# A change to a kernel

A Trainium2 kernel in raw Bass. Each change is traced through the code before it is run; then its result is given, and at the end why.

## The inputs

The reference program's inputs, by name, type and shape:

~~~text
L0_attn_x: float32 [1, 2048, 128]
L0_attn_Wqkv: float32 [384, 128]
L0_attn_Wproj: float32 [128, 128]
L0_attn_bproj: float32 [128]
L0_ffn_ln1_w: float32 [128]
L0_ffn_ln1_b: float32 [128]
L0_ffn_ln2_w: float32 [128]
L0_ffn_ln2_b: float32 [128]
L0_ffn_conv_w: float32 [128, 1, 3]
L0_ffn_attn_w: float32 [128, 384]
L0_ffn_proj_w: float32 [128, 128]
L0_ffn_router_w: float32 [128, 4]
L0_ffn_expert_wv: float32 [4, 128, 1024]
L0_ffn_expert_proj: float32 [4, 512, 128]
L1_attn_w_in: float32 [256, 128]
L1_attn_b_in: float32 [256]
L1_attn_w_a: float32 [128, 1, 32]
L1_attn_b_a: float32 [128]
L1_attn_w_b: float32 [128, 1, 32]
L1_attn_b_b: float32 [128]
L1_attn_w_out: float32 [128, 256]
L1_attn_b_out: float32 [128]
L1_ffn_W_fc: float32 [512, 128]
L1_ffn_W_proj: float32 [128, 512]
L2_attn_Wq: float32 [128, 128]
L2_attn_Wk: float32 [128, 128]
L2_attn_Wv: float32 [128, 128]
L2_attn_Wm1: float32 [32, 128]
L2_attn_bm1: float32 [32]
L2_attn_Wm2: float32 [16, 32]
L2_attn_bm2: float32 [16]
L2_attn_Wproj: float32 [128, 128]
L2_attn_Wfc: float32 [512, 128]
L2_attn_Wcp: float32 [128, 512]
L2_ffn_W_r: float32 [128, 128]
L2_ffn_W_k: float32 [128, 128]
L2_ffn_W_v: float32 [128, 128]
L2_ffn_mu_r: float32 [128]
L2_ffn_mu_k: float32 [128]
L3_attn_W_Q: float32 [128, 128]
L3_attn_W_KV: float32 [128, 256]
L3_attn_W1: float32 [128, 128]
L3_attn_b1: float32 [128]
L3_attn_W2: float32 [128, 128]
L3_attn_b2: float32 [128]
L3_ffn_w1: float32 [128, 512]
L3_ffn_b1: float32 [512]
L3_ffn_w2: float32 [512, 128]
L3_ffn_b2: float32 [128]
~~~

## The kernel

This version passes the check below. Parts that the changes do not touch are left out, as marked.

~~~python
from contextlib import ExitStack
import numpy as np
import concourse.bass as bass
from concourse import mybir
F32 = mybir.dt.float32
BF16 = mybir.dt.bfloat16
I32 = mybir.dt.int32
ALU = mybir.AluOpType
ACT = mybir.ActivationFunctionType
AX = mybir.AxisListType
P = 128
T = 2048
NT = T // P
TB = 4
BL = TB * P
NB = T // BL
H = 16
D = P // H
EPS = 1e-5
FF = 512
FC = FF // P
# ... lines 22 to 24 left out
PACK = [
# ... lines 26 to 35 left out
    ("f_w1", FF), ("f_b1", FC), ("f_w2", FC * P),
# ... lines 37 to 47 left out
class Chain:
    def __init__(self, eng, sem, base=0):
        self.eng, self.sem, self.base, self.n = eng, sem, base, 0
# ... lines 51 to 53 left out
    def wait(self):
        self.eng.wait_ge(self.sem, self.base + self.n)
def alone(eng, M):
    eng.sem_inc(M.s_alone, 1)
class Scratch:
    def __init__(self, nc, ctx, layer):
        self.nc, self.ctx, self.layer, self.sems = nc, ctx, layer, []
        ctx.callback(self.clear)
    def clear(self):
        if self.sems:
            self.nc.clear_and_free_semaphores(self.sems)
            self.nc.all_engine_barrier()
    def sb(self, name, shape, dt=F32):
        return self.ctx.enter_context(self.nc.sbuf_tensor(f"{self.layer}_{name}", shape, dt))
    def ps(self, name, shape, dt=F32):
        return self.ctx.enter_context(self.nc.psum_tensor(f"{self.layer}_{name}", shape, dt))
    def sem(self, name):
        self.sems.append(self.nc.alloc_semaphore(f"{self.layer}_{name}"))
        return self.sems[-1]
def norm_stats(dve, M, own, src, st, mv, eps=EPS):
    for j in range(TB):
        own(dve.bn_stats(st[:, j, :], src(j)))
    own.wait()
    dve.memset(M.spare[:, 0:1], 0.0)
    for j in range(TB):
        own(dve.bn_aggr(mv[:, j, :], st[:, j, :]))
    own.wait()
    return own(dve.tensor_scalar(mv[:, :, 1], mv[:, :, 1], eps, None, ALU.add))
def norm_apply(dve, own, src, mv, rstd, dst):
# ... lines 83 to 89 stand in the diff
        self.out = S.sb(name + "_out", [P, TB, P])
        self.var = S.sem(name + "_var_ready")
# ... lines 92 to 98 stand in the diff
        dve.wait_ge(self.inv, i + 1)
        norm_apply(dve, own, src, self.mv, self.rstd, self.out)
        own.wait()
    def dve(self, dve, M, own, src, i):
        self.stats(dve, M, own, src)
        self.apply(dve, own, src, i)
    def pool(self, pool, M, i):
        pool.wait_ge(self.var, i + 1)
        pool.tensor_tensor(self.rstd[:, :], self.mv[:, :, 1], M.mhalf[:, 0:TB], ALU.pow).then_inc(self.inv, 1)
def turn(pe, M, dst, src):
    for j in range(TB):
        last = pe.transpose(dst[:, j * P:(j + 1) * P], src[:, j, :], M.eye)
    return last
class Front:
    def __init__(self, S, pad=0, hT=None):
        self.norm = Norm(S, "front")
        self.pad = pad
        self.hT = hT if hT is not None else S.sb("hT", [P, pad + BL])
        self.bank = S.ps("front_bank", [P, BL])
        self.turned = S.sem("front_turned")
        self.ready = S.sem("front_ready")
    def stats(self, dve, M, own, i):
        self.norm.stats(dve, M, own, lambda j: M.X[:, i * TB + j, :])
    def apply(self, dve, M, own, i, after=None):
        if after is not None:
            dve.wait_ge(self.turned, after)
        self.norm.apply(dve, own, lambda j: M.X[:, i * TB + j, :], i)
        dve.sem_inc(self.norm.done, 1)
    def dve(self, dve, M, own, i):
        self.stats(dve, M, own, i)
        self.apply(dve, M, own, i)
    def pool(self, pool, M, i):
        self.norm.pool(pool, M, i)
    def pe(self, pe, M, i):
        pe.wait_ge(self.norm.done, i + 1)
        turn(pe, M, self.bank, self.norm.out).then_inc(self.turned, 1)
    def act(self, act, i, dst=None):
        act.wait_ge(self.turned, i + 1)
# ... lines 137 to 144 stand in the diff
        self.norm.stats(dve, M, own, y)
    def apply(self, dve, M, own, y, i):
        self.norm.apply(dve, own, y, i)
        own(dve.tensor_tensor(M.X[:, bass.ts(i, TB), :], M.X[:, bass.ts(i, TB), :], self.norm.out[:, :, :], ALU.add))
        own.wait()
        dve.sem_inc(self.norm.done, 1)
    def dve(self, dve, M, own, y, i):
        self.stats(dve, M, own, y, i)
        self.apply(dve, M, own, y, i)
    def pool(self, pool, M, i):
        self.norm.pool(pool, M, i)
def blocks(eng, body, last=NB):
# ... lines 157 to 167 stand in the diff
    ctx = M.ctx
    M.W = ctx.enter_context(nc.sbuf_tensor("weights", [P, NW], F32))
    M.X = ctx.enter_context(nc.sbuf_tensor("x", [P, NT, P], F32))
    M.rows = ctx.enter_context(nc.sbuf_tensor("rows", [1, len(ROWS) * P], F32))
    M.ones = ctx.enter_context(nc.sbuf_tensor("ones", [1, P], F32))
    M.eyeb = ctx.enter_context(nc.sbuf_tensor("eyeb", [P, P], BF16))
    M.mhalf = ctx.enter_context(nc.sbuf_tensor("mhalf", [P, NT], F32))
    M.causal = ctx.enter_context(nc.sbuf_tensor("causal", [P, P], BF16))
    M.spare = ctx.enter_context(nc.sbuf_tensor("spare", [P, 1], F32))
    M.s_first = ctx.enter_context(nc.semaphore("first_loads"))
    M.s_rest = ctx.enter_context(nc.semaphore("other_loads"))
    M.s_alone = ctx.enter_context(nc.semaphore("waits_passed"))
    s_const = ctx.enter_context(nc.semaphore("constants"))
    M.w = lambda name, a=0, n=None: M.W[:, AT[name][0] + a:AT[name][0] + (AT[name][1] if n is None else a + n)]
    M.row = lambda name: M.rows[0:1, ROWS.index(name) * P:(ROWS.index(name) + 1) * P]
    M.eye = M.w("eye")
    cuts = [0, AT["m_ln1w"][0], AT["c_in"][0], AT["t_q"][0], NW]
    N_FIRST = 16 * 3
    M.N_REST = 16 * (2 + len(cuts) - 2)
# ... lines 187 to 212 left out
def head_mix(nc, M):
    with ExitStack() as ctx:
        S = Scratch(nc, ctx, "l0")
        front, tail = Front(S), Tail(S)
        qkvP = [S.ps(f"qkvP{k}", [P, 3 * P]) for k in range(2)]
        oP = S.ps("oP", [P, BL])
        yP = S.ps("yP", [P, TB, P])
# ... lines 220 to 238 left out
        PER = 59
        with nc.Block() as block:
# ... lines 241 to 244 left out
            def _(pe):
                def products(i, tiles):
                    for j in tiles:
                        if not (isinstance(i, int) and i * TB + j < 2):
                            pe.wait_ge(s_qkv, i * TB + j - 1)
                        pe.matmul(qkvP[j % 2][:, :], front.hT[:, j * P:(j + 1) * P], M.w("l0_qkv"),
# ... lines 251 to 255 left out
                def body(i, more):
# ... lines 257 to 262 left out
                    for j in range(TB):
                        pe.matmul(yP[:, j, :], oT[:, j * P:(j + 1) * P], M.w("l0_proj"), start=True, stop=False)
                        last = pe.matmul(yP[:, j, :], M.ones[0:1, :], M.row("l0_bproj"), start=False, stop=True)
                    last.then_inc(tail.y, 1)
# ... lines 267 to 269 left out
            def _(act):
                def evacuate(i, j):
# ... lines 272 to 274 left out
                    act.copy(qkv[:, j % 2, :], qkvP[j % 2][:, :]).then_inc(s_qkv, 1)
# ... lines 276 to 282 left out
                def body(i, more):
# ... lines 284 to 292 left out
                    act.copy(oT[:, :], oP[:, :]).then_inc(s_oT, 1)
# ... lines 294 to 296 left out
            def _(pool):
                def body(i, first, more):
                    for j in range(TB):
                        if j == 1 and not first:
                            tail.pool(pool, M, i - 1)
# ... lines 302 to 317 left out
                tail.pool(pool, M, NB - 1)
            @block.vector
            def _(dve):
                def scores(own, i, j):
# ... lines 322 to 333 left out
                    own(dve.tensor_tensor(s3, s3, mx[:, :].rearrange("p (h a) -> p h a", a=1).broadcast_to([P, H, H]), ALU.subtract))
# ... lines 335 to 348 left out
                y = lambda j: yP[:, j, :]
                def body(i, first, more, base):
                    own = Chain(dve, own_dve, base)
                    scores(own, i, 0)
                    if not first:
                        tail.stats(dve, M, own, y, i - 1)
                    scores(own, i, 1)
                    if not first:
                        tail.apply(dve, M, own, y, i - 1)
# ... lines 358 to 375 left out
                with dve.Fori(1, NB - 1) as i:
                    assert body(i, False, True, n + (i - 1) * PER) == PER
                n += (NB - 2) * PER
                n += body(NB - 1, False, False, n)
                tail.dve(dve, M, Chain(dve, own_dve, n), y, NB - 1)
GH = 4
# ... lines 382 to 389 left out
        S = Scratch(nc, ctx, "l1")
        M.U = S.sb("u", [P, NT, P])
# ... lines 392 to 404 left out
def rotary_qkv(nc, M):
    with ExitStack() as ctx:
        S = Scratch(nc, ctx, "l1a")
        outer, inner = Norm(S, "outer"), Norm(S, "inner")
        turnP = S.ps("turnP", [P, BL])
        qkvP = [S.ps(f"qkvP{k}", [P, 3 * P]) for k in range(2)]
        hT = S.sb("hT", [P, 2 + BL])
# ... lines 412 to 430 left out
        PER = 63
        with nc.Block() as block:
# ... lines 433 to 451 left out
            def _(act):
                def begin(i):
                    act.wait_ge(s_hist, i + 1)
                    act.wait_ge(s_turned, i + 1)
                    act.activation(hT[:, 2:2 + BL], turnP[:, :], ACT.Identity, scale=M.w("m_ln1w"), bias=M.w("m_ln1b")).then_inc(s_hT, 1)
                def body(i, first, more):
                    def slots(j):
# ... lines 459 to 461 left out
                        act.copy(k4[:, :, 0:3, :], p4)
                        act.copy(k4[:, :, 3:5, :], p4[:, :, 0:2, :])
                        act.copy(k4[:, :, 5:6, :], p4[:, :, 0:1, :]).then_inc(s_putk, 1)
                    for j in range(TB):
# ... lines 466 to 468 left out
                        act.copy(M.V[:, i * TB + j, :, :], qkvP[j % 2][:, 2 * P:3 * P].rearrange("p (h d) -> p h d", h=H))
                        act.copy(qk[:, j % 2, :], qkvP[j % 2][:, 0:2 * P]).then_inc(s_qk, 1)
# ... lines 471 to 518 left out
            def _(dve):
                x_tile = lambda i: lambda j: M.X[:, i * TB + j, :]
                outer_tile = lambda j: outer.out[:, j, :]
                def between(own, i):
                    outer.apply(dve, own, x_tile(i), i)
                    own(dve.tensor_copy(M.U[:, bass.ts(i, TB), :] if not isinstance(i, int) else M.U[:, i * TB:i * TB + TB, :], outer.out[:, :, :]))
                    inner.stats(dve, M, own, outer_tile)
                def finish(own, i, after=None):
                    if after is not None:
# ... lines 528 to 530 left out
                def tile(own, i, j, first):
# ... lines 532 to 541 left out
                    own(dve.tensor_tensor(r4[:, :, 0, :], t14[:, :, 0, :], t24[:, :, 0, :], ALU.subtract))
# ... lines 543 to 551 left out
                    own(dve.tensor_tensor(rot[:, 1, :], rot[:, 0, :], pj[:, 0, :], ALU.subtract))
# ... lines 553 to 555 left out
                    own(dve.tensor_tensor(pj[:, 2, :], rot[:, 1, :], pj[:, 1, :], ALU.subtract))
# ... lines 557 to 596 left out
def attention(nc, M):
# ... lines 598 to 645 left out
    with ExitStack() as ctx:
        S = Scratch(nc, ctx, "l1b")
        bank = [S.ps(f"ring{k}", [P, BL]) for k in range(RING)]
# ... lines 649 to 673 left out
        s_y = S.sem("o_normalised")
# ... lines 675 to 678 left out
        def tensor_step(pe, s, g, base):
            items = merged(firsts if s is not None else [], seconds if g is not None else [])
            banks, count = ring(items), {}
            k, n, u, e, f = 0, 0, 0, 0, 0
            def take(it):
                b, before = banks[it]
                if before is not None:
                    pe.wait_ge(s_max if before[0] == U_ else s_tfree, count[before])
# ... lines 687 to 690 left out
            for it in items:
                if it[0] == T_:
                    t = it[1]
                    tP = take(it)
                    for w in range(4):
                        src = (M.Ks if w < 2 else M.Qs)[:, t, bass.ds(s * GH + 2 * (w % 2), 2), :]
# ... lines 697 to 700 left out
                elif it[0] == Q_:
# ... lines 702 to 704 left out
                    for w in range(4):
                        src = M.Qs[:, 2 * it[1] + w % 2, bass.ds(g * GH + 2 * (w // 2), 2), :]
# ... lines 707 to 710 left out
                elif it[0] == U_:
                    _, t, h, c = it
                    if h == 0 and c == 0:
                        pe.wait_ge(s_tfree, count[(T_, t)])
# ... lines 715 to 724 left out
                elif it[0] == E_:
# ... lines 726 to 730 left out
                    if kt == 0 and p == 0:
                        pe.wait_ge(s_tfree, count[(Q_, 2 * qc + 1)])
# ... lines 733 to 763 left out
        def scalar_step(act, s, g, base):
# ... lines 765 to 767 left out
            for it in items:
# ... lines 769 to 797 left out
                elif it[0] == R_:
                    act.wait_ge(s_pv, g * NEX + e)
                    act.copy(OT[:, :], oP[:, :]).then_inc(s_oT, 1)
                elif it[0] == N_:
                    act.wait_ge(s_y, g * NB + n + 1)
                    act.wait_ge(s_tfull, base + k + 1)
                    tP = bank[banks[it][0]]
                    act.copy(OK[:, :, :, :], tP[:, :].rearrange("p (t h r) -> p t h r", t=TB, h=GH)).then_inc(s_tfree, 1)
                    k += 1
                    n += 1
        OWN = 6
        base_of = lambda s: TURNS_A + (s - 1) * (TURNS_A + TURNS_B)
        def vector_step(dve, s, g, base, ownbase):
# ... lines 811 to 815 left out
            def normalise(qc, turns, _):
# ... lines 817 to 819 left out
                dve.tensor_tensor(M.Y[:, TB * qc:TB * qc + TB, bass.ds(g * GH, GH), :], OK[:, :, :, 0:D],
                                  rec[:, :, :, :].broadcast_to([P, TB, GH, D]), ALU.mult).then_inc(s_y, 1)
# ... lines 822 to 837 left out
            if s is not None:
# ... lines 839 to 847 left out
                own(dve.tensor_tensor(nm[:, 1, :, :], nm[:, 0, :, :], slot(0), ALU.subtract))
# ... lines 849 to 851 left out
                own(dve.tensor_tensor(nm[:, 2, :, :], nm[:, 1, :, :], slot(1), ALU.subtract))
# ... lines 853 to 859 left out
        def pool_step(pool, s, g):
            if s is not None:
                if g is not None:
# ... lines 863 to 865 left out
        with nc.Block() as block:
# ... lines 867 to 881 left out
            def _(dve):
                dve.memset(mx[:, :, :, :], -3.0e38).then_inc(own_dve, 1)
                dve.sem_inc(s_y, 1)
                dve.wait_ge(own_dve, 1)
                n = 1 + vector_step(dve, 0, None, 0, 1)
                PER = OWN + NB
                with dve.Fori(1, NG) as s:
                    assert vector_step(dve, s, s - 1, base_of(s), n + (s - 1) * PER) == PER
                vector_step(dve, None, NG - 1, base_of(NG), n + (NG - 1) * PER)
# ... lines 891 to 901 left out
def project(nc, M):
    with ExitStack() as ctx:
        S = Scratch(nc, ctx, "l1c")
        tP = [S.ps(f"tP{k}", [P, BL]) for k in range(2)]
        yP = [S.ps(f"yP{k}", [P, TB, P]) for k in range(2)]
        hT = S.sb("headsT", [P, BL])
# ... lines 908 to 911 left out
        s_y = S.sem("product_in_psum")
        s_u = S.sem("u_updated")
        s_e = S.sem("expert_weights_loaded")
        with nc.Block() as block:
# ... lines 916 to 926 left out
            def _(pe):
                with pe.Fori(0, NB) as i:
# ... lines 929 to 931 left out
                    for j in range(TB):
                        last = pe.matmul(yP[0][:, j, :], hT[:, j * P:(j + 1) * P], M.w("m_proj"), start=True, stop=True)
                    last.then_inc(s_y, 1)
                    pe.wait_ge(s_u, i + 1)
            @block.scalar
            def _(act):
                with act.Fori(0, NB) as i:
                    act.wait_ge(s_t, i + 1)
                    act.copy(hT[:, :], tP[0][:, :]).then_inc(s_hT, 1)
            @block.vector
            def _(dve):
                with dve.Fori(0, NB) as i:
                    dve.wait_ge(s_y, i + 1)
                    u = M.U[:, bass.ts(i, TB), :]
                    dve.tensor_tensor(u, u, yP[0][:, :, :], ALU.add).then_inc(s_u, 1)
def experts(nc, M):
    with ExitStack() as ctx:
        S = Scratch(nc, ctx, "l1d")
        inner, tail = Norm(S, "inner"), Tail(S)
        turnP = S.ps("turnP", [P, BL])
        gP = [S.ps(f"gP{k}", [P, BL]) for k in range(2)]
        vP = [S.ps(f"vP{k}", [P, BL]) for k in range(2)]
        yP = [S.ps(f"yP{k}", [P, TB, P]) for k in range(2)]
        hT = S.sb("hT", [P, BL])
# ... lines 956 to 968 left out
        s_a = S.sem("act_ready")
        s_y = S.sem("expert_in_psum")
        s_acc = S.sem("expert_added")
        own_dve = S.sem("own_dve")
        N_FRONT = 13
        N_TAIL = 14
        PER = 26 + N_FRONT + N_TAIL
        wv = lambda n: M.E[:, n:n + P]
        u_tile = lambda i: lambda j: M.U[:, i * TB + j, :]
        with nc.Block() as block:
            @block.tensor
            def _(pe):
# ... lines 981 to 983 left out
                def logits(i):
                    pe.wait_ge(s_hT, i + 1)
                    for j in range(TB):
                        last = pe.matmul(turnP[:, j * NE:(j + 1) * NE], hT[:, j * P:(j + 1) * P], M.w("m_router"), start=True, stop=True)
                    last.then_inc(s_lg, 1)
                def body(i, more):
                    def down(e):
                        pe.wait_ge(s_a, (i * NE + e) * FC + FC)
                        if e >= 2:
                            pe.wait_ge(s_acc, i * NE + e - 1)
                        for j in range(TB):
                            for c in range(FC):
                                last = pe.matmul(yP[e % 2][:, j, :], a[:, e % 2, c, j * P:(j + 1) * P],
                                                 M.E[:, WV + (e * FC + c) * P:WV + (e * FC + c + 1) * P], start=(c == 0), stop=(c == FC - 1))
                        last.then_inc(s_y, 1)
                    for e in range(NE):
                        for c in range(FC):
                            n = e * FC + c
                            if n >= 2:
                                pe.wait_ge(s_a, i * NE * FC + n - 1)
                            pe.matmul(gP[n % 2][:, :], wv(e * 2 * FF + c * P), hT[:, :], start=True, stop=True)
                            pe.matmul(vP[n % 2][:, :], wv(e * 2 * FF + FF + c * P), hT[:, :], start=True, stop=True).then_inc(s_gP, 1)
# ... lines 1006 to 1012 left out
                    if more:
                        logits(i + 1)
                        pe.wait_ge(s_a, i * NE * FC + NE * FC)
# ... lines 1016 to 1020 left out
            def _(act):
                def begin(i):
                    act.wait_ge(s_turned, i + 1)
                    act.activation(hT[:, :], turnP[:, :], ACT.Identity, scale=M.w("m_ln2w"), bias=M.w("m_ln2b")).then_inc(s_hT, 1)
                def body(i, more):
                    for n in range(NE * FC):
                        act.wait_ge(s_gP, i * NE * FC + n + 1)
                        if n >= 2:
                            act.wait_ge(s_a, i * NE * FC + n - 1)
                        act.activation(sg[:, n % 2, :], gP[n % 2][:, :], ACT.Silu).then_inc(s_sg, 1)
                    if more:
                        begin(i + 1)
                        act.wait_ge(s_a, i * NE * FC + NE * FC)
# ... lines 1034 to 1036 left out
            def _(pool):
                inner.pool(pool, M, 0)
                inner.pool(pool, M, 1)
                with pool.Fori(1, NB - 1) as i:
                    tail.pool(pool, M, i - 1)
                    inner.pool(pool, M, i + 1)
                tail.pool(pool, M, NB - 2)
                tail.pool(pool, M, NB - 1)
            @block.vector
            def _(dve):
                def add(own, i, e):
                    dve.wait_ge(s_y, i * NE + e + 1)
                    for j in range(TB):
                        u = M.U[:, i * TB + j, :]
                        own(dve.scalar_tensor_tensor(u, yP[e % 2][:, j, :], pick[:, j, e:e + 1], u, ALU.mult, ALU.add))
                    own.wait()
                    dve.sem_inc(s_acc, 1)
                def routes(own, i):
# ... lines 1055 to 1065 left out
                    for e in range(1, NE):
                        own(dve.tensor_tensor(pick[:, :, e], hit[:, :, e], left[:, (e - 1) % 2, :], ALU.mult))
                        own.wait()
                        if e + 1 < NE:
                            own(dve.tensor_tensor(left[:, e % 2, :], left[:, (e - 1) % 2, :], pick[:, :, e], ALU.subtract))
                            own.wait()
                def body(i, first, more, base):
                    own = Chain(dve, own_dve, base)
                    for e in range(NE):
                        for c in range(FC):
                            n = e * FC + c
                            if e == 1 and c == 2 and not first:
                                tail.stats(dve, M, own, u_tile(i - 1), i - 1)
                            if e == 2 and c == 0 and not first:
                                tail.apply(dve, M, own, u_tile(i - 1), i - 1)
# ... lines 1081 to 1087 left out
                            if e >= 2 and c == 0:
                                dve.wait_ge(s_y, i * NE + e - 1)
                            dve.tensor_tensor(a[:, e % 2, c, :], sg[:, n % 2, :], vP[n % 2][:, :], ALU.mult).then_inc(s_a, 1)
# ... lines 1091 to 1095 left out
                    dve.sem_inc(tail.y, 1)
# ... lines 1097 to 1102 left out
                with dve.Fori(1, NB - 1) as i:
                    assert body(i, False, True, n + (i - 1) * PER) == PER
                n += (NB - 2) * PER
                n += body(NB - 1, False, False, n)
                tail.dve(dve, M, Chain(dve, own_dve, n), u_tile(NB - 1), NB - 1)
def long_conv(nc, M):
    G = 8
    PADW = CK - 4
    with ExitStack() as ctx:
        S = Scratch(nc, ctx, "l2")
        front, tail = Front(S, pad=3), Tail(S)
        zP = [S.ps(f"zP{k}", [P, BL]) for k in range(2)]
        cP = [S.ps(f"cP{k}", [P, BL]) for k in range(2)]
        yP = S.ps("yP", [P, TB, P])
# ... lines 1117 to 1134 left out
        FRONT = 13
        PER = 29
        with nc.Block() as block:
            @block.tensor
            def _(pe):
                pe.wait_ge(s_set, 5)
                front.pe(pe, M, 0)
                def body(i, more):
                    pe.wait_ge(front.ready, i + 1)
                    for n in range(G):
                        if n >= 2:
                            pe.wait_ge(s_z, i * G + n - 1)
                        for a in range(4):
                            last = pe.matmul(zP[n % 2][32 * a:32 * a + 32, :], M.w("c_in", 32 * n, 32),
                                             front.hT[:, 3 - a:3 - a + BL], start=True, stop=True)
# ... lines 1150 to 1161 left out
                    for j in range(TB):
                        for half in range(2):
                            pe.matmul(yP[:, j, :], ga[:, half, j * P:(j + 1) * P], M.w("c_out", half * P, P),
                                      start=(half == 0), stop=False)
                        last = pe.matmul(yP[:, j, :], M.ones[0:1, :], M.row("c_bout"), start=False, stop=True)
                    last.then_inc(tail.y, 1)
                blocks(pe, body)
            @block.scalar
            def _(act):
# ... lines 1171 to 1174 left out
                def body(i, more):
                    for n in range(G):
                        act.wait_ge(s_zP, i * G + n + 1)
                        act.activation(z[:, n, PADW:PADW + BL], zP[n % 2][:, :], ACT.Identity,
                                       bias=M.w("c_inb", n, 1)).then_inc(s_z, 1)
                    for half in range(2):
                        act.wait_ge(s_cP, i * 2 + half + 1)
                        act.activation(th[:, half, :], cP[half][:, :], ACT.Tanh, scale=0.5, bias=hb[:, half:half + 1]).then_inc(s_th, 1)
# ... lines 1183 to 1188 left out
            def _(pool):
                pool.memset(z[:, :, 0:PADW], 0.0).then_inc(s_set, 1)
                pool.memset(front.hT[:, 0:3], 0.0).then_inc(s_set, 1)
# ... lines 1192 to 1198 left out
                def body(i, more):
# ... lines 1200 to 1203 left out
                    pool.tensor_copy(front.hT[:, 0:3], front.hT[:, BL:BL + 3]).then_inc(s_hist, 1)
# ... lines 1205 to 1214 left out
                    tail.pool(pool, M, i)
                blocks(pool, body)
            @block.vector
            def _(dve):
# ... lines 1219 to 1221 left out
                own = Chain(dve, own_dve)
                front.dve(dve, M, own, 0)
                assert own.n == FRONT
                def body(i, more):
                    own = Chain(dve, own_dve, FRONT + i * PER)
                    if more:
                        front.stats(dve, M, own, i + 1)
                        front.apply(dve, M, own, i + 1, after=i + 1)
                    for half in range(2):
                        dve.wait_ge(s_th, i * 2 + half + 1)
                        own(dve.tensor_scalar(sg[:, half, :], th[:, half, :], 0.5, 0.5, ALU.mult, ALU.add))
                    own.wait()
                    for half, b in ((0, "c_ba"), (1, "c_bb")):
                        dve.scalar_tensor_tensor(ga[:, half, :], cP[half][:, :], M.w(b), sg[:, 1 - half, :],
                                                 ALU.add, ALU.mult).then_inc(s_ga, 1)
                    tail.dve(dve, M, own, lambda j: yP[:, j, :], i)
                    assert own.n == PER - (0 if more else FRONT), own.n
                blocks(dve, body)
STEPS = 5
# ... lines 1241 to 1255 stand in the diff
        s_y = S.sem("product_in_psum")
# ... lines 1257 to 1272 stand in the diff
                        for c in range(FC):
                            last = pe.matmul(yP[:, j, :], a[:, c, j * P:(j + 1) * P], M.w(w_out, c * P, P),
                                             start=(c == 0), stop=(spiking and c == FC - 1))
                        if not spiking:
                            last = pe.matmul(yP[:, j, :], M.ones[0:1, :], M.row("f_b2"), start=False, stop=True)
                    last.then_inc(s_y if spiking else tail.y, 1)
                    if more:
                        front.pe(pe, M, i + 1)
                front.pe(pe, M, 0)
                blocks(pe, body)
            @block.scalar
            def _(act):
                def body(i, more):
# ... lines 1286 to 1303 stand in the diff
                    own = Chain(dve, own_dve, FRONT + i * PER)
# ... lines 1305 to 1336 stand in the diff
                            front.apply(dve, M, own, i + 1, after=i + 1)
                        tail.dve(dve, M, own, lambda j: yP[:, j, :], i)
                    dve.sem_inc(s_yfree, 1)
                    assert own.n == PER - (0 if more else FRONT), own.n
                dve.sem_inc(s_yfree, 1)
                own = Chain(dve, own_dve)
                front.dve(dve, M, own, 0)
                assert own.n == FRONT
                blocks(dve, body)
def spiking_layer(nc, M):
    feed_forward(nc, M, "l3", "s_fc", "s_proj", True)
def last_layer(nc, M):
    feed_forward(nc, M, "l7", "f_w1", "f_w2", False)
def surprise_memory(nc, M):
    with ExitStack() as ctx:
        S = Scratch(nc, ctx, "l4")
        front, tail = Front(S), Tail(S)
        bank = [S.ps(f"bank{k}", [P, BL]) for k in range(3)]
        yP = S.ps("yP", [P, TB, P])
        q, k_, g, dec = (S.sb(n, [P, BL]) for n in ("q", "k", "surprise", "decay"))
        half = S.sb("tanh_half", [P, BL])
        m1 = S.sb("m1", [32, BL])
        hb = S.sb("half_bias", [P, 1])
        u = S.sb("u", [P, 2, BL])
        st = S.sb("state", [P, 2, BL])
# ... lines 1362 to 1369 left out
        r = S.sb("relu", [P, 2, BL])
# ... lines 1371 to 1385 left out
        s_y = S.sem("y_in_sbuf")
# ... lines 1387 to 1391 left out
        s_hP = S.sem("hidden_in_psum")
        s_r = S.sem("relu_ready")
        s_a = S.sem("act_ready")
# ... lines 1395 to 1397 left out
        FRONT = 13
        FIRST, PER = 2 + FRONT, 64
        with nc.Block() as block:
            @block.tensor
            def _(pe):
                def body(i, more):
                    pe.wait_ge(front.ready, i + 1)
                    hT = front.hT[:, :]
                    pe.matmul(bank[0][0:32, :], M.w("g_m1"), hT, start=True, stop=True).then_inc(s_m1P, 1)
                    pe.matmul(bank[1][:, :], M.w("g_k"), hT, start=True, stop=True).then_inc(s_kP, 1)
                    pe.matmul(bank[2][:, :], M.w("g_q"), hT, start=True, stop=True).then_inc(s_qP, 1)
                    pe.wait_ge(s_m1, i + 1)
                    pe.matmul(bank[0][:, :], M.w("g_m2")[0:32, :], m1[:, :], start=True, stop=True).then_inc(s_gP, 1)
                    pe.wait_ge(s_k, i + 1)
                    pe.wait_ge(s_q, i + 1)
                    for j in range(D):
                        if j >= 2:
                            pe.wait_ge(s_u, i * D + j - 1)
                        pe.matmul(bank[1 + j % 2][:, :], M.w("g_v", j * P, P), hT, start=True, stop=True).then_inc(s_vP, 1)
                    pe.wait_ge(s_prod, i * D + D)
                    for t in range(TB):
                        for j in range(D):
                            last = pe.matmul(yP[:, t, :], prod[:, j, t * P:(t + 1) * P], M.w("g_proj", j * P, P),
# ... lines 1421 to 1427 left out
                    for c in range(FC):
                        if c >= 2:
                            pe.wait_ge(s_a, i * FC + c - 1)
                        pe.matmul(bank[1 + c % 2][:, :], M.w("g_fc", c * P, P), ynT[:, :], start=True, stop=True).then_inc(s_hP, 1)
                    pe.wait_ge(s_a, i * FC + FC)
                    for t in range(TB):
                        for c in range(FC):
                            last = pe.matmul(yP[:, t, :], a[:, c, t * P:(t + 1) * P], M.w("g_cp", c * P, P),
# ... lines 1436 to 1440 left out
            def _(act):
                act.activation(hb[:, :], M.w("g_bm2"), ACT.Copy, scale=0.5).then_inc(own_act, 1)
                act.wait_ge(own_act, 1)
                def body(i, more):
                    act.wait_ge(s_m1P, i + 1)
                    act.activation(m1[:, :], bank[0][0:32, :], ACT.Relu, bias=M.w("g_bm1")[0:32, :]).then_inc(s_m1, 1)
                    act.wait_ge(s_qP, i + 1)
                    act.copy(q[:, :], bank[2][:, :]).then_inc(s_q, 1)
                    act.wait_ge(s_gP, i + 1)
                    act.activation(half[:, :], bank[0][:, :], ACT.Tanh, scale=0.5, bias=hb[:, :]).then_inc(s_g, 1)
                    act.wait_ge(s_yP, i + 1)
                    act.copy(y[:, :, :], yP[:, :, :]).then_inc(s_y, 1)
# ... lines 1453 to 1455 left out
                    act.copy(ynT[:, :], bank[0][:, :]).then_inc(s_ynT, 1)
                    for c in range(FC):
                        act.wait_ge(s_hP, i * FC + c + 1)
                        if c >= 2:
                            act.wait_ge(s_a, i * FC + c - 1)
                        act.activation(r[:, c % 2, :], bank[1 + c % 2][:, :], ACT.Relu).then_inc(s_r, 1)
# ... lines 1462 to 1464 left out
            def _(pool):
                front.pool(pool, M, 0)
                def body(i, more):
                    for j in range(D):
                        pool.wait_ge(s_st, i * D + j + 1)
                        pool.tensor_tensor(prod[:, j, :], q[:, :], st[:, j % 2, :], ALU.mult).then_inc(s_prod, 1)
# ... lines 1471 to 1474 left out
                    tail.pool(pool, M, i)
                blocks(pool, body)
            @block.vector
            def _(dve):
# ... lines 1479 to 1484 left out
                def body(i, more):
                    own = Chain(dve, own_dve, i * PER + FIRST)
# ... lines 1487 to 1495 left out
                    for j in range(D):
# ... lines 1497 to 1502 left out
                        own(dve.tensor_tensor_scan(st[:, j % 2, :], dec[:, :], u[:, j % 2, :], last_state[:, j:j + 1], ALU.mult, ALU.add))
                        own.wait()
                        dve.sem_inc(s_st, 1)
                        own(dve.tensor_copy(last_state[:, j:j + 1], st[:, j % 2, BL - 1:BL]))
# ... lines 1507 to 1509 left out
                    dve.wait_ge(s_y, i + 1)
# ... lines 1511 to 1514 left out
                    own(dve.tensor_scalar(ms[:, 1, :], ms[:, 0, :], 1.0 / P, float(np.finfo(np.float32).eps), ALU.mult, ALU.add))
# ... lines 1516 to 1522 left out
                    for c in range(FC):
                        dve.wait_ge(s_r, i * FC + c + 1)
                        dve.tensor_tensor(a[:, c, :], r[:, c % 2, :], bank[1 + c % 2][:, :], ALU.mult).then_inc(s_a, 1)
                    dve.wait_ge(s_mlp, i + 1)
                    own(dve.tensor_tensor(out[:, :, :], y[:, :, :], yP[:, :, :], ALU.add))
                    own.wait()
                    dve.sem_inc(tail.y, 1)
                    tail.dve(dve, M, own, lambda j: out[:, j, :], i)
                    assert own.n == PER - (0 if more else FRONT), own.n
                blocks(dve, body)
def channel_mix(nc, M):
    with ExitStack() as ctx:
        S = Scratch(nc, ctx, "l5")
        front, tail = Front(S, pad=1), Tail(S)
        kP = S.ps("kP", [P, BL])
        rP = S.ps("rP", [P, TB, P])
        vP = S.ps("vP", [P, TB, P])
# ... lines 1540 to 1543 left out
        relu = S.sb("relu", [P, BL])
# ... lines 1545 to 1553 left out
        s_r = S.sem("tanh_ready")
# ... lines 1555 to 1557 left out
        FRONT = 13
        FIRST, PER = 3 + FRONT, 33
        with nc.Block() as block:
# ... lines 1561 to 1577 left out
            def _(act):
                def body(i, more):
                    act.wait_ge(s_kP, i + 1)
                    act.activation(relu[:, :], kP[:, :], ACT.Relu).then_inc(s_relu, 1)
                    act.wait_ge(s_rP, i + 1)
                    act.activation(half[:, :, :], rP[:, :, :], ACT.Tanh, scale=0.5).then_inc(s_r, 1)
# ... lines 1584 to 1589 left out
            def _(pool):
                norms(pool, M, front, tail)
            @block.vector
            def _(dve):
# ... lines 1594 to 1597 left out
                first(dve.memset(front.hT[:, 0:1], 0.0))
# ... lines 1599 to 1602 left out
                def body(i, more):
                    own = Chain(dve, own_dve, i * PER + FIRST)
                    dve.wait_ge(front.ready, i + 1)
                    for k, dst in ((0, xr), (1, xk)):
                        own(dve.tensor_scalar(now[:, k, :], front.hT[:, 1:1 + BL], mu[k], None, ALU.mult))
                        own.wait()
                        own(dve.scalar_tensor_tensor(dst[:, :], front.hT[:, 0:BL], rest[:, k:k + 1], now[:, k, :], ALU.mult, ALU.add))
                    own.wait()
                    dve.sem_inc(s_mix, 1)
                    dve.tensor_copy(front.hT[:, 0:1], front.hT[:, BL:BL + 1]).then_inc(s_keep, 1)
# ... lines 1613 to 1616 left out
                    dve.tensor_tensor(ka[:, :], relu[:, :], kP[:, :], ALU.mult).then_inc(s_ka, 1)
                    dve.wait_ge(s_r, i + 1)
# ... lines 1619 to 1623 left out
                    dve.sem_inc(tail.y, 1)
                    tail.dve(dve, M, own, lambda j: y[:, j, :], i)
                    assert own.n == PER - (0 if more else FRONT), own.n
# ... lines 1627 to 1633 left out
def test_time_mlp(nc, M):
    with ExitStack() as ctx:
        S = Scratch(nc, ctx, "l6")
        M.hT = S.sb("hT_all", [P, T])
        M.kT = S.sb("kT_all", [P, T])
        M.vT = S.sb("vT_all", [P, T])
        M.M1 = S.sb("M1_all", [P, T])
        M.Kt = S.sb("K_all", [P, T])
        M.W1, M.W2h, M.W2T = (S.sb(n, [P, P]) for n in ("W1", "W2_half", "W2T"))
        M.before4, M.before2 = S.sb("before4", [P, P]), S.sb("before2", [P, P])
        M.b1, M.b2 = S.sb("b1", [P, 1]), S.sb("b2", [P, 1])
# ... lines 1645 to 1647 left out
def keys_and_values(nc, M):
    with ExitStack() as ctx:
        S = Scratch(nc, ctx, "l6a")
        front = Front(S)
        kvP = [S.ps(f"kvP{k}", [P, BL]) for k in range(2)]
        gramP = S.ps("gramP", [P, TB, P])
        keyP = S.ps("keyP", [P, BL])
# ... lines 1655 to 1662 left out
        PER = 13
        with nc.Block() as block:
            @block.tensor
            def _(pe):
                front.pe(pe, M, 0)
                def body(i, more):
                    pe.wait_ge(front.ready, i + 1)
                    for n in range(2):
                        last = pe.matmul(kvP[n][:, :], M.w("t_kv", n * P, P), front.hT[:, :], start=True, stop=True)
# ... lines 1672 to 1687 left out
            def _(act):
                block_of = lambda x, i: x[:, i * BL:(i + 1) * BL] if isinstance(i, int) else x[:, bass.ds(i * BL, BL)]
                def begin(i):
                    act.wait_ge(front.turned, i + 1)
                    act.copy(block_of(M.hT, i), front.bank[:, :])
                    front.act(act, i)
                def body(i, more):
                    act.wait_ge(s_kvP, i + 1)
                    act.copy(k4[:, :], kvP[0][:, :]).then_inc(s_k, 1)
                    act.copy(block_of(M.kT, i), kvP[0][:, :])
                    if more:
                        begin(i + 1)
                    act.copy(block_of(M.vT, i), kvP[1][:, :])
                    act.wait_ge(s_keyP, i + 1)
                    act.copy(block_of(M.Kt, i), keyP[:, :]).then_inc(s_key, 1)
# ... lines 1703 to 1709 left out
            def _(dve):
# ... lines 1711 to 1716 left out
                def body(i, more):
                    own = Chain(dve, own_dve, i * PER + n)
                    if more:
                        front.stats(dve, M, own, i + 1)
                        front.apply(dve, M, own, i + 1, after=i + 1)
                        assert own.n == PER, own.n
# ... lines 1723 to 1728 left out
def learn(nc, M):
    with ExitStack() as ctx:
        S = Scratch(nc, ctx, "l6b")
        hTP, hP, oP, gP, aaP, eeP, etP, dP = (S.ps(n, [P, BL]) for n in ("hTP", "hP", "oP", "gP", "aaP", "eeP", "etP", "dP"))
# ... lines 1733 to 1744 left out
        sem = lambda n: S.sem(n)
# ... lines 1746 to 1748 left out
        s_hP = sem("h_in_psum")
# ... lines 1750 to 1796 left out
        class Step:
            def __init__(self, c, it, NI, n0, k0, q0, p, buf=0, first=False, last=False):
                self.n = n0 + c * NI + it
                self.k = k0 + c * (NI - 1) + it
                self.q = q0 + c * (NI - 1) + it - 1
                self.p, self.first, self.last = p, first, last
                self.ae = ae[buf]
# ... lines 1804 to 1810 left out
        def tensor_pass(pe, NI, n0, k0, q0, c0):
            def body(s, c=None):
                if s.first:
                    pe.transpose(b_(hP), hb[:, :], M.eye).then_inc(s_hP, 1)
                else:
                    pe.wait_ge(s_G, s.n)
                    pe.matmul(b_(hTP), G4[:, :], M1[:, :], start=False, stop=True).then_inc(s_hT, 1)
                    pe.matmul(b_(hP), M1[:, :], G4[:, :], start=False, stop=True).then_inc(s_hP, 1)
# ... lines 1819 to 1855 left out
        def scalar_pass(act, NI, n0, k0, q0, c0):
            def body(s, c=None):
# ... lines 1858 to 1863 left out
                act.wait_ge(s_hP, s.n + 1)
                act.activation(tt[:, :], b_(hP), ACT.Tanh, scale=0.5).then_inc(s_tt, 1)
                if s.first:
                    act.wait_ge(s_d1, c0 + c + 1)
                    act.copy(M1[:, :], M.M1[:, bass.ts(c, P)])
                    act.copy(Kt[:, :], M.Kt[:, bass.ts(c, P)]).then_inc(s_m1, 1)
                act.wait_ge(s_et, s.n + 1)
                act.copy(E[:, :], b_(etP)).then_inc(s_E, 1)
# ... lines 1872 to 1874 left out
        def vector_pass(dve, NI, n0, k0, q0, c0):
            def body(s, c=None):
                aT, eT = s.ae[:, 0, :], s.ae[:, 1, :]
                if s.first:
                    dve.wait_ge(s_h0, c0 + c + 1)
                    dve.tensor_scalar(hb[:, :], b_(hTP), M.b1[:, :], None, ALU.add).then_inc(s_hb, 1)
                    dve.tensor_scalar(bv[:, :], M.vT[:, bass.ts(c, P)], M.b2[:, :], -GS, ALU.subtract, ALU.mult).then_inc(s_bv, 1)
# ... lines 1882 to 1885 left out
                dve.scalar_tensor_tensor(A2[:, s.p, :], tt[:, :], 1.0, b_(hP), ALU.add, ALU.mult).then_inc(s_A, 1)
                dve.wait_ge(s_A, s.n + 1)
                dve.scalar_tensor_tensor(w[:, :], tt[:, :], 1.0, A2[:, s.p, :], ALU.subtract, ALU.mult).then_inc(s_w, 1)
# ... lines 1889 to 1893 left out
                dve.scalar_tensor_tensor(z[:, :], tt[:, :], 2.0, w[:, :], ALU.mult, ALU.subtract).then_inc(s_z, 1)
# ... lines 1895 to 1914 left out
        def pool_pass(pool, NI, n0, k0, q0, c0):
            pool.wait_ge(s_set, 1 if n0 == 0 else 2)
            with pool.Fori(0, NCH) as c:
                own = (c0 + c) * POOL_CH
                pool.wait_ge(s_e, n0 + c * NI + NI)
                pool.tensor_tensor(diff0[:, :, :], ae[1][:, :, :], ae[0][:, :, :], ALU.subtract).then_inc(own_pool, 1)
                pool.tensor_tensor(diff[:, :, :], ae[2][:, :, :], ae[1][:, :, :], ALU.subtract).then_inc(own_pool, 1)
# ... lines 1922 to 2006 left out
def answer(nc, M):
    with ExitStack() as ctx:
        S = Scratch(nc, ctx, "l6c")
        tail = Tail(S)
        qP, hP, oP = (S.ps(n, [P, BL]) for n in ("qP", "hP", "oP"))
        yP = S.ps("yP", [P, TB, P])
# ... lines 2013 to 2015 left out
        s_hP = S.sem("hidden_in_psum")
# ... lines 2017 to 2021 left out
        PER = 14
        with nc.Block() as block:
            @block.tensor
            def _(pe):
                def query(i):
                    hT = M.hT[:, i * BL:(i + 1) * BL] if isinstance(i, int) else M.hT[:, bass.ds(i * BL, BL)]
                    pe.matmul(qP[:, :], M.w("t_q"), hT, start=True, stop=True).then_inc(s_qP, 1)
                def body(i, more):
                    pe.wait_ge(s_q, i + 1)
                    pe.matmul(hP[:, :], M.W1[:, :], q[:, :], start=True, stop=True).then_inc(s_hP, 1)
# ... lines 2032 to 2039 left out
                    last.then_inc(tail.y, 1)
# ... lines 2041 to 2043 left out
            def _(act):
                def query(i):
                    act.wait_ge(s_qP, i + 1)
                    act.copy(q[:, :], qP[:, :]).then_inc(s_q, 1)
                def body(i, more):
                    act.wait_ge(s_hP, i + 1)
                    act.activation(hs[:, :], hP[:, :], ACT.Silu, bias=M.b1[:, :]).then_inc(s_h, 1)
# ... lines 2051 to 2053 left out
                    act.activation(yT[:, :], oP[:, :], ACT.Identity, scale=2.0, bias=M.b2[:, :]).then_inc(s_yT, 1)
# ... lines 2055 to 2070 left out
        M = Mem()
        M.ctx = ctx
        M.experts_w = experts_w
# ... lines 2074 to 2144 left out
~~~

## The check

Each version is built for the chip and then run in the instruction-level simulator with its race detector on. The run must end, and the outputs must be finite and agree with the reference within bounds. A version can fail by a data race, a semaphore race, a deadlock, NaN or inf, wrong values, a read of memory that it has not written, or a refusal by the build. The simulator fills memory that was never written with NaN and refuses most reads of bytes that still belong to an earlier tile.

## Change 1, to the kernel above

~~~diff
--- before.py
+++ after.py
@@ -83,7 +83,8 @@
     for j in range(TB):
         own(dve.tensor_scalar(dst[:, j, :], src(j), mv[:, j, 0:1], rstd[:, j:j + 1], ALU.subtract, ALU.mult))
 class Norm:
-    def __init__(self, S, name):
+    def __init__(self, S, name, eps=EPS):
+        self.eps = eps
         self.st = S.sb(name + "_st", [P, TB, 6])
         self.mv = S.sb(name + "_mv", [P, TB, 2])
         self.rstd = S.sb(name + "_rstd", [P, TB])
@@ -92,7 +93,7 @@
         self.inv = S.sem(name + "_rstd_ready")
         self.done = S.sem(name + "_normalised")
     def stats(self, dve, M, own, src):
-        norm_stats(dve, M, own, src, self.st, self.mv)
+        norm_stats(dve, M, own, src, self.st, self.mv, self.eps)
         own.wait()
         dve.sem_inc(self.var, 1)
     def apply(self, dve, own, src, i):
@@ -137,8 +138,8 @@
         dst = self.hT[:, self.pad:self.pad + BL] if dst is None else dst
         act.copy(dst, self.bank[:, :]).then_inc(self.ready, 1)
 class Tail:
-    def __init__(self, S):
-        self.norm = Norm(S, "tail")
+    def __init__(self, S, eps=EPS):
+        self.norm = Norm(S, "tail", eps)
         self.y = S.sem("y_ready")
     def stats(self, dve, M, own, y, i):
         dve.wait_ge(self.y, i + 1)
@@ -157,11 +158,13 @@
     with eng.Fori(0, last - 1) as i:
         body(i, True)
     body(last - 1, False)
-def norms(pool, M, front, tail):
+def norms(pool, M, front, tail, between=None):
     front.pool(pool, M, 0)
     def body(i, more):
         if more:
             front.pool(pool, M, i + 1)
+        if between is not None:
+            between(i)
         tail.pool(pool, M, i)
     blocks(pool, body)
 def load(nc, M, x, w, rows, causal):
@@ -1241,15 +1244,18 @@
 def feed_forward(nc, M, layer, w_in, w_out, spiking):
     with ExitStack() as ctx:
         S = Scratch(nc, ctx, layer)
-        front, tail = Front(S), Tail(S)
-        hP = [S.ps(f"hP{k}", [P, BL]) for k in range(2)]
+        front, tail = Front(S), Tail(S, EPS * STEPS ** 2 if spiking else EPS)
+        hP = [S.ps(f"hP{k}", [P, BL]) for k in range(FC)]
         yP = S.ps("yP", [P, TB, P])
-        r = S.sb("relu", [P, 2, BL])
+        r = S.sb("relu", [P, FC, BL])
         a = S.sb("act", [P, FC, BL])
+        mem = S.sb("membrane", [P, 2, BL])
+        spk = S.sb("spike", [P, 2, BL])
+        cnt = S.sb("count", [P, TB, P])
         cur = S.sb("current", [P, BL])
-        mem = S.sb("membrane", [P, 2, BL])
-        spk = S.sb("spike", [P, BL])
-        cnt = S.sb("count", [P, 2, TB, P])
+        s_cur = S.sem("current_ready")
+        s_spk = S.sem("spike_ready")
+        s_cnt = S.sem("spike_counted")
         s_hP = S.sem("hidden_in_psum")
         s_r = S.sem("relu_ready")
         s_a = S.sem("act_ready")
@@ -1257,16 +1263,14 @@
         own_dve = S.sem("own_dve")
         s_yfree = S.sem("product_used")
         FRONT = 13
-        PER = 47 if spiking else 27
+        PER = 41 if spiking else 27
         with nc.Block() as block:
             @block.tensor
             def _(pe):
                 def body(i, more):
                     pe.wait_ge(front.ready, i + 1)
                     for c in range(FC):
-                        if c >= 2:
-                            pe.wait_ge(s_a, i * FC + c - 1)
-                        pe.matmul(hP[c % 2][:, :], M.w(w_in, c * P, P), front.hT[:, :], start=True, stop=True).then_inc(s_hP, 1)
+                        pe.matmul(hP[c][:, :], M.w(w_in, c * P, P), front.hT[:, :], start=True, stop=True).then_inc(s_hP, 1)
                     pe.wait_ge(s_a, i * FC + FC)
                     pe.wait_ge(s_yfree, i + 1)
                     for j in range(TB):
@@ -1286,18 +1290,26 @@
                     for c in range(FC):
                         act.wait_ge(s_hP, i * FC + c + 1)
                         if spiking:
-                            if c >= 2:
-                                act.wait_ge(s_a, i * FC + c - 1)
-                            act.activation(r[:, c % 2, :], hP[c % 2][:, :], ACT.Relu).then_inc(s_r, 1)
+                            act.activation(r[:, c, :], hP[c][:, :], ACT.Relu).then_inc(s_r, 1)
                         else:
-                            act.activation(a[:, c, :], hP[c % 2][:, :], ACT.Relu, bias=M.w("f_b1", c, 1)).then_inc(s_a, 1)
+                            act.activation(a[:, c, :], hP[c][:, :], ACT.Relu, bias=M.w("f_b1", c, 1)).then_inc(s_a, 1)
+                    if spiking:
+                        act.wait_ge(s_y, i + 1)
+                        act.copy(cur[:, :], yP[:, :, :].rearrange("p j f -> p (j f)")).then_inc(s_cur, 1)
                     if more:
                         front.act(act, i + 1)
                 front.act(act, 0)
                 blocks(act, body)
             @block.gpsimd
             def _(pool):
-                norms(pool, M, front, tail)
+                def counts(i):
+                    c = cnt[:, :, :].rearrange("p j f -> p (j f)")
+                    for n in range(1, STEPS - 1):
+                        pool.wait_ge(s_spk, i * (STEPS - 1) + n + 1)
+                        if n >= 2:
+                            pool.wait_ge(s_cnt, i * (STEPS - 2) + n - 1)
+                        pool.tensor_tensor(c, c, spk[:, n % 2, :], ALU.add).then_inc(s_cnt, 1)
+                norms(pool, M, front, tail, counts if spiking else None)
             @block.vector
             def _(dve):
                 def body(i, more):
@@ -1305,32 +1317,35 @@
                     if spiking:
                         for c in range(FC):
                             dve.wait_ge(s_r, i * FC + c + 1)
-                            dve.tensor_tensor(a[:, c, :], r[:, c % 2, :], hP[c % 2][:, :], ALU.mult).then_inc(s_a, 1)
+                            dve.tensor_tensor(a[:, c, :], r[:, c, :], hP[c][:, :], ALU.mult).then_inc(s_a, 1)
                         if more:
                             front.stats(dve, M, own, i + 1)
                             front.apply(dve, M, own, i + 1, after=i + 1)
-                        dve.wait_ge(s_y, i + 1)
-                        y = yP[:, :, :].rearrange("p j f -> p (j f)")
-                        c2 = [cnt[:, k, :, :].rearrange("p j f -> p (j f)") for k in range(2)]
-                        own(dve.tensor_copy(cur[:, :], y))
-                        own(dve.tensor_copy(mem[:, 0, :], y))
+                        dve.wait_ge(s_cur, i + 1)
+                        c = cnt[:, :, :].rearrange("p j f -> p (j f)")
+                        m0, m1 = mem[:, 0, :], mem[:, 1, :]
+                        own(dve.tensor_scalar(c, cur[:, :], 1.0, None, ALU.is_gt))
+                        own(dve.scalar_tensor_tensor(m1, cur[:, :], 0.9, cur[:, :], ALU.mult, ALU.add))
                         own.wait()
-                        own(dve.tensor_scalar(c2[0], mem[:, 0, :], 1.0, None, ALU.is_gt))
-                        own.wait()
+                        dve.sem_inc(s_spk, 1)
                         for n in range(1, STEPS):
-                            s = c2[0] if n == 1 else spk[:, :]
-                            own(dve.scalar_tensor_tensor(mem[:, 1, :], mem[:, 0, :], 0.9, cur[:, :], ALU.mult, ALU.add))
+                            former = c if n == 1 else spk[:, (n - 1) % 2, :]
+                            if n > 1:
+                                own(dve.scalar_tensor_tensor(m1, m0, 0.9, cur[:, :], ALU.mult, ALU.add))
+                                own.wait()
+                            own(dve.tensor_tensor(m0, m1, former, ALU.subtract))
                             own.wait()
-                            own(dve.tensor_tensor(mem[:, 0, :], mem[:, 1, :], s, ALU.subtract))
+                            if n > 2:
+                                dve.wait_ge(s_cnt, i * (STEPS - 2) + n - 2)
+                            own(dve.tensor_scalar(spk[:, n % 2, :], m0, 1.0, None, ALU.is_gt))
                             own.wait()
-                            own(dve.tensor_scalar(spk[:, :], mem[:, 0, :], 1.0, None, ALU.is_gt))
-                            own.wait()
-                            own(dve.tensor_tensor(c2[n % 2], c2[(n - 1) % 2], spk[:, :], ALU.add))
-                        own.wait()
-                        own(dve.tensor_scalar(c2[1], c2[(STEPS - 1) % 2], 1.0 / STEPS, None, ALU.mult))
+                            if n < STEPS - 1:
+                                dve.sem_inc(s_spk, 1)
+                        dve.wait_ge(s_cnt, i * (STEPS - 2) + STEPS - 2)
+                        own(dve.tensor_tensor(c, c, spk[:, (STEPS - 1) % 2, :], ALU.add))
                         own.wait()
                         dve.sem_inc(tail.y, 1)
-                        tail.dve(dve, M, own, lambda j: cnt[:, 1, j, :], i)
+                        tail.dve(dve, M, own, lambda j: cnt[:, j, :], i)
                     else:
                         if more:
                             front.stats(dve, M, own, i + 1)
~~~

### Trace

**Step 1. Hunks in order.**
- `Norm` gains `eps`, stored as `self.eps`. `Norm.stats` passes it to `norm_stats`, which already had an `eps` parameter.
- `Tail.__init__` gains `eps` and hands it to its norm.
- `norms` gains `between`, called between the front and tail Pool work.
- `feed_forward`: `hP` goes from 2 to `FC` banks and `r` from 2 to `FC` slots. `spk` becomes two slots and `cnt` one. New semaphores are `s_cur`, `s_spk`, `s_cnt`. `PER` goes from 47 to 41.
- PE drops its `c >= 2` wait on `s_a`.
- ScalarE drops the same wait, indexes by `c`, and copies `yP` into `cur`.
- Pool runs `counts`, adding spikes 1 to 3 into `cnt`.
- VectorE computes spikes and membrane, adds the last spike, and drops the 1/STEPS scaling.

**Step 2. Space.** FC = 512/128 = 4. PSUM holds `front_bank`, four `hP` and `yP`, each 512 fp32 = 2 KiB, so 6 of 8 banks. In SBUF, `r` grows 4 KiB per partition, `spk` grows 2 KiB and `cnt` shrinks 2 KiB, a net of 4 KiB. The layer's own buffers come to roughly 35 KiB. The `l4` layer lists more than that (`prod` is indexed over eight slots of 2 KiB, beside `a`, `u`, `st` and others), and each layer frees its scratch, so the peak lies elsewhere.

**Step 3. Does `PER` match?** Front: 4 `bn_stats`, 4 `bn_aggr`, 1 add, 4 applies = 13. Tail: 9 + 4 + 1 = 14. The spiking part has 2 at the start, 2 for n = 1, 3 each for n = 2, 3, 4, and 1 at the end, which is 14. The sum is 41. With `more` false it is 28 = 41 - 13, as the assert demands. The non-spiking branch keeps 27.

**Step 4. May PE lose the `s_a` wait on `hP`?** Within a block the four matmuls write four different banks. Across blocks, PE itself passes `pe.wait_ge(s_a, i * FC + FC)` before the down product, hence before block i+1. When spiking, `s_a` comes from the VectorE multiply, which waited on `s_r` from the ReLU, so both readers of each bank have finished. When not spiking, `s_a` comes from the activation that reads the bank. ScalarE and VectorE reads of one `hP[c]` are separated by `s_r`. The Trainium skill's collision rule (two engines on one bank and quadrant at once) is respected, since PE works ahead only in other banks.

**Step 5. `r` without its wait.** In block i+1 ScalarE overwrites `r[:, c, :]`, last read by VectorE's multiply in block i. ScalarE already passed `act.wait_ge(s_y, i + 1)` in block i; that product followed all four `s_a` increments. The order holds through PE.

**Step 6. `cur` and `yP`.** ScalarE writes `cur` after `s_y >= i+1`. Could VectorE still read the previous `cur`? PE issued that product after `s_yfree >= i+1`. One increment comes before the blocks, so for i = 1 the second is needed, from the end of block 0, behind `own.wait()` in every step and in the tail. The old readers are done.

`yP` is overwritten in block i+1 only after `s_yfree >= i+2`. VectorE gives that after passing `dve.wait_ge(s_cur, i + 1)`, and `s_cur` is attached to the copy that read `yP`. The write of `a` in block i+1 also needs PE's reads finished. `s_cur` follows `s_y` on the last matmul, and the Trainium skill states matmuls complete in program order. That too is ordered.

**Step 7. Spike handshake, block 0 (STEPS = 5).** VectorE writes `c` and `m1`, waits, and raises `s_spk` to 1.
- n = 1: `m0 = m1 - c`, waited. `spk[1]` is written and waited, then `s_spk` = 2. Pool's n = 1 waits for 2, so its write of `c` follows VectorE's read of `c`.
- n = 2: `m1`, then `m0 = m1 - spk[1]`. `spk[0]` is written with no `s_cnt` wait, and `s_spk` = 3. No Pool add has used `spk[0]` in this block. Pool's n = 2 waits for 3 and for `s_cnt >= 1`, its own first add.
- n = 3: wait `s_cnt >= 1`, so Pool finished reading `spk[1]`. It is rewritten and `s_spk` = 4. Pool's n = 3 waits for 4 and for `s_cnt >= 2`.
- n = 4: wait `s_cnt >= 2`, so `spk[0]` is free. It is written without an increment.
- End: wait `s_cnt >= 3`, then `c += spk[0]`; (STEPS - 1) % 2 = 0 is the right slot.

**Step 8. Middle and last block.** Per block `s_spk` gains 4 and `s_cnt` gains 3, matching the factors `STEPS - 1` and `STEPS - 2`. Block 1: Pool's first wait is 4 + 2 = 6, and VectorE stands at 5 after its start and 6 after n = 1. VectorE's waits are 4, 5 and 6. Block 3: Pool waits 14, 15, 16 and the final `s_cnt` is 12. Each semaphore has one incrementing engine, so no other increment can satisfy a wait.

Is `cnt` still in use when block i+1 overwrites it? Its readers are VectorE's n = 1 subtraction, its closing add, and the tail's `bn_stats` and apply, all followed by `own.wait()`, and Pool's adds, all covered by the final `s_cnt` wait. The first write of `spk[1]` in block i+1 is covered by the same wait on Pool's n = 3.

**Step 9. Membrane buffers.** `m1` is rewritten only after the subtraction that read it was waited for. `m0` is rewritten after both its readers, the comparison and the scaled add, were waited for. The opening scaled add of a block touches neither an unfinished `m1` read nor `c`. Every spike slot has been written before it is read.

**Step 10. Can the engines block one another?** Pool's order in block i is front(i+1), counts(i), tail(i). VectorE's order is multiplies, front stats and apply (i+1), wait for `s_cur`, spikes, tail(i). These agree. ScalarE's wait for `s_y` needs PE, which needs `s_a` from the multiplies; none of these depends on front(i+1). ScalarE then waits for `turned` i+2, which needs VectorE's front apply, issued before VectorE's `s_cur` wait. VectorE's `after=i+1` concerns the earlier transpose, already done. The last block skips front on all engines.

**Step 11. Operands.** Pool's add uses SBUF fp32 only, so the rule that GPSIMD cannot access PSUM is kept. The ScalarE copy reads fp32 PSUM into SBUF, 512 elements on both sides. VectorE's two-input operations read SBUF tensors, apart from one PSUM input in the multiply.

**Step 12. Values.** Formerly m was set to cur, c to m > 1, and the next m to 0.9m + cur - c. The new opening gives the same recurrence. The count is no longer divided by 5, so mean and deviation are five times larger and variance 25 times larger. `EPS * STEPS ** 2` scales epsilon by 25, so the normalised result is unchanged. `channel_mix` calls `norms` without `between` and keeps its behaviour, and every other `Tail` keeps `EPS`.

**Step 13. Weighing.** No fault remains. The riskiest new access is Pool's in-place add on `cnt`, shared with VectorE. It is closed by `pool.wait_ge(s_spk, i * (STEPS - 1) + n + 1)` at its start and `dve.wait_ge(s_cnt, i * (STEPS - 2) + STEPS - 2)` at its end. The forecast is that the version passes.

Verdict before the run: it passes the check (chance of passing: 94 in 100).

### Result

The version passed the check.

## Why change 1 passed

A near version failed with a data race:

~~~text
PsumBankConflict: PSUM bank conflict (core 0): Activation READ(l3_yP) and the earlier DVE READ(l3_yP) both use PSUM bank 5, partitions 0-31, and nothing orders them: the earlier instruction is DVE instruction #1663 and engine Activation is only synchronized with DVE instructions through #1648.
[cut]
~~~

From that version to this one:

~~~diff
--- before.py
+++ after.py
@@ -1322,11 +1322,9 @@
                             front.stats(dve, M, own, i + 1)
                             front.apply(dve, M, own, i + 1, after=i + 1)
-                        dve.wait_ge(s_y, i + 1)
-                        y = yP[:, :, :].rearrange("p j f -> p (j f)")
+                        dve.wait_ge(s_cur, i + 1)
                         c = cnt[:, :, :].rearrange("p j f -> p (j f)")
                         m0, m1 = mem[:, 0, :], mem[:, 1, :]
-                        own(dve.tensor_scalar(c, y, 1.0, None, ALU.is_gt))
-                        dve.wait_ge(s_cur, i + 1)
-                        own(dve.scalar_tensor_tensor(m1, y, 0.9, cur[:, :], ALU.mult, ALU.add))
+                        own(dve.tensor_scalar(c, cur[:, :], 1.0, None, ALU.is_gt))
+                        own(dve.scalar_tensor_tensor(m1, cur[:, :], 0.9, cur[:, :], ALU.mult, ALU.add))
                         own.wait()
                         dve.sem_inc(s_spk, 1)
~~~

The easiest place to break was `yP`. ScalarE now copies it to `cur` as soon as `act.wait_ge(s_y, i + 1)` passes. The printed VectorE code takes its spike input only from `cur`, after `dve.wait_ge(s_cur, i + 1)`, and `s_cur` is raised by that copy, so in the spiking layer only ScalarE reads the `yP` bank.

The near version shows what this prevents. VectorE waited on `s_y` too and ran `own(dve.tensor_scalar(c, y, 1.0, None, ALU.is_gt))` straight from `yP`. Both engines were released by the same increment and nothing ordered the two reads. The message names an Activation READ and a DVE READ of `l3_yP` in bank 5. The DVE read is that `is_gt`: the only other VectorE read of `yP`, the scaled add, stood behind `s_cur`, which the copy raises, and the next block's copy is ordered after both by `s_yfree` and `s_y`.

The deciding rule, from the message and the Trainium skill's PSUM page, is that two engines must not access one bank and quadrant unordered, reads against reads included. The page says the chip raises `PSUM_COLLISION` and that colliding reads mostly return wrong data; not run on a chip here.

The version before the change was safe because VectorE copied `yP` itself and ScalarE never read it.

The trace in hindsight. The forecast was right. Step 6 decided the `yP` order: `s_cur` is attached to the copy, and VectorE's `s_yfree` increment comes behind it. Step 11 states that, of VectorE's two-input operations, only the multiply has a PSUM input; the near version's `is_gt` has one tensor input and would not fall under it. Neither step asks whether ScalarE and VectorE might read `yP` together, the fault of the near version, and step 13 ranks Pool's add on `cnt` as riskiest instead. Recounted: 13 + 14 + 14 = 41, Pool waits 14, 15, 16 in block 3, final `s_cnt` 12. Step 2's comparison with `l4` leans on shapes of `prod` and others that are left out; the result settles that space sufficed. It also settles the Pool handshake in the simulator, not on a chip.

To carry over. When a change gives a PSUM bank a second reading engine, check that a semaphore orders the two readers, because a wait on the same producer releases both at once and read against read still collides.
